# A change to a kernel

A Trainium2 kernel in raw Bass. Each change is traced through the code before it is run; then its result is given, and at the end why.

## The inputs

From the reference program:

~~~python
kernel_name = 'mk_cond_seq_d1_seqx_r4_0988b1'
~~~

The reference program's inputs, by name, type and shape:

~~~text
x: float32 [8, 512, 256]
itok_B_6_14: int32 [8]
L0_cond_ln_g: float32 [256]
L0_cond_ln_b: float32 [256]
L0_cond_subj_emb: float32 [32, 64]
L0_cond_hyp_w1: float32 [64, 128]
L0_cond_hyp_b1: float32 [128]
L0_cond_hyp_w2: float32 [128, 128]
L0_cond_hyp_b2: float32 [128]
L0_cond_sty_w1: float32 [128, 64]
L0_cond_sty_b1: float32 [64]
L0_cond_sty_w2: float32 [64, 512]
L0_cond_sty_b2: float32 [512]
L0_cond_router_w: float32 [256, 8]
L0_cond_exp_w1: float32 [8, 256, 1024]
L0_cond_exp_b1: float32 [8, 1024]
L0_cond_exp_w2: float32 [8, 1024, 256]
L0_cond_exp_b2: float32 [8, 256]
~~~

## The kernel

This version passes the check below. Parts that the changes do not touch are left out, as marked.

~~~python
from contextlib import ExitStack
import concourse.bass as bass
from concourse import mybir
F32 = mybir.dt.float32
F16 = mybir.dt.float16
I32 = mybir.dt.int32
ALU = mybir.AluOpType
ACT = mybir.ActivationFunctionType
AX_X = mybir.AxisListType.X
P = 128
B, T, D = 8, 512, 256
E, FF = 8, 1024
NSUBJ, SE, SH = 32, 64, 128
N = B * T
KD = D // P
FC = FF // P
JB = T // P
NJ = N // P
BP = 4
EP = 32
PARTS = ((0, BP * JB), (BP * JB, NJ))
NBLK = E * NJ
NH = NBLK // P
TILES = (2 * N + E * (P - 1)) // P
ROWS = N + P + 8
HROW = D + E
WSCALE = 64.0
LN_EPS, T_EPS = 1e-5, 1e-8
UNIT = 2 * FF
UNITS = 2 * E
CHUNK = 512
NSLOT = 8
NHG = 4
NQ = UNIT // CHUNK
FIRST = [(0, 0), (0, 2), (0, 1), (0, 3), (1, 0), (1, 1), (1, 2), (1, 3)]
CHUNKS = 2 * E * (UNIT // CHUNK)
# ... lines 37 to 40 left out
P_SW2 = P_SW1 + SH // 2
P_RW = P_SW2 + 2 * D
P_SUBJ = P_RW + KD * EP
P_END = P_SUBJ + SE
C_ID, C_SLOT, C_NEGT, C_SLOTCOL, C_Q, C_DJ, C_DESC, C_TOK2, C_T1024 = 0, 128, 256, 328, 400, 401, 405, 413, 415
C_KEY = C_T1024 + 72
C_LAST = C_KEY + E
C_EPS = C_LAST + NH * E
C_END = C_EPS + 2
def moe_kernel(nc, x, ids, exp_w1, exp_w2, exp_b2, params, consts, consts16, out):
    h_dram = nc.dram_tensor("h_rows", (ROWS, HROW), F32).ap()
    x_v = x.rearrange("b (p j) d -> b p (j d)", j=JB)
    out_v = out[0:N, :].rearrange("(b p j) d -> b p (j d)", b=B, j=JB)
    h_v = h_dram[0:N, 0:D].rearrange("(b p j) d -> b p j d", b=B, j=JB)
# ... lines 55 to 57 left out
    with ExitStack() as ctx:
        def sb(name, shape, dt=F32):
            return ctx.enter_context(nc.sbuf_tensor(name, shape, dt))
        def sem(name):
            return ctx.enter_context(nc.semaphore(name))
# ... lines 63 to 67 left out
        BT = JB * D
# ... lines 69 to 73 left out
        d1, d2, oh1, tm, ex, comb = (wlo32[:, T0 + i * NBLK:T0 + (i + 1) * NBLK] for i in range(6))
        ge = wlo32[:, T0 + 6 * NBLK:T0 + 6 * NBLK + 72 * E]
        sums = wlo32[:, T0 + 9 * NBLK:T0 + 10 * NBLK]
        lgT = [wlo32[:, T0 + 10 * NBLK + i * T:T0 + 10 * NBLK + (i + 1) * T] for i in range(2)]
        stage = sb("stage", [P, NSLOT, CHUNK])
        cst = sb("cst", [P, C_END])
        c16 = sb("c16", [P, 5 * P], F16)
        par_ = sb("par", [P, P_END])
        zero = sb("zero", [P, HROW])
        hid32 = sb("hid32", [P, 2, FF])
        hidhi = sb("hidhi", [P, 2, FF], F16)
        hidlo = sb("hidlo", [P, 2, FF], F16)
        b2row = sb("b2row", [P, E * D])
# ... lines 87 to 104 left out
        tmv = sb("tmv", [P, B * KD, 2])
        tnv = sb("tnv", [P, 8, B * KD])
        hA = sb("hA", [P, B * KD])
        hB = sb("hB", [P, B * KD])
        m8 = sb("m8", [P, 6, NJ])
        selh = sb("selh", [P, NBLK], F16)
        selp = sb("selp", [P, NBLK + 1], F16)
        dsel = sb("dsel", [P, NBLK], F16)
        ne = sb("ne", [P, 12, E])
        nei = sb("nei", [P, 6, E], I32)
        adj = sb("adj", [P, 3, NH])
        ca16 = sb("ca16", [P, NH], F16)
        stcol = sb("stcol", [P, 2 * NH])
        table = sb("table", [P, NH, P + 2], F16)
        rtile = sb("rtile", [P, 2 + 72 + 8], I32)
        etile = sb("etile", [P, 2 + 72 + 8], I32)
        rkf = sb("rkf", [P, 72])
# ... lines 122 to 124 left out
        rj = sb("rj", [P, 2])
        held_gp = sb("held_gp", [1, 2])
        held_ve = sb("held_ve", [1, 1])
        banks = [ctx.enter_context(nc.psum_tensor(f"bank{i}", [P, 512], F32)) for i in range(8)]
# ... lines 129 to 133 left out
        bk_cnt = banks[1]
        bk_pre = banks[2]
        bk_col = banks[3]
        bk_hid = banks[0:2]
        bk_y = banks[2:4]
        bk_g = banks[4]
        bk_tab = banks[6]
        ident = cst[:, C_ID:C_ID + P]
        slotrow = cst[:, C_SLOT:C_SLOT + P]
        desc = cst[:, C_DESC:C_DESC + E]
        qcol = cst[:, C_Q:C_Q + 1]
        upto, ones16, before16, shift16, cross16 = (c16[:, i * P:(i + 1) * P] for i in range(5))
        vcol = par_[:, 0:VEC]
        hw1 = par_[0:SE, P_HW1:P_HW1 + SH]
        hw2 = par_[:, P_HW2:P_HW2 + SH]
        sw1 = par_[:, P_SW1:P_SW1 + SH // 2]
        sw2 = par_[0:SH // 2, P_SW2:P_SW2 + 2 * D]
        rw = par_[:, P_RW:P_RW + KD * EP]
# ... lines 152 to 161 left out
        s_nrm, s_xn, s_tr, s_mc, s_h2 = (sem("token_norm_ready"), sem("x_normalised"), sem("x_transposed"),
                                         sem("modulation_ready"), sem("h_modulated"))
        s_lgt, s_lgs = sem("logits_by_expert"), sem("logits_by_expert_copied")
        s_back, s_log, s_hrow, s_hst = sem("h_rows_transposed"), sem("logits_done"), sem("h_rows_copied"), sem("h_rows_stored")
        s_v, s_gp = sem("vector_chain"), sem("combine_chain")
        s_d, s_exp, s_sum, s_rec = sem("logits_less_max"), sem("router_exp"), sem("combine_sums_ready"), sem("combine_reciprocals_ready")
        s_sel, s_cnt, s_ord, s_perm = sem("selection_ready"), sem("counts_done"), sem("expert_order_ready"), sem("selection_permuted")
        s_ds, s_ccol, s_ca, s_col, s_dp = (sem("selection_steps_ready"), sem("block_counts_done"), sem("block_counts_padded"),
                                           sem("block_starts_done"), sem("prefix_done"))
        s_comb, s_combst = sem("combine_ready"), sem("combine_stored")
        s_whi, s_wlo = sem("w_hi_ready"), sem("w_lo_ready")
        s_rk, s_et = sem("tile_rank_steps"), sem("tile_experts_ready")
        s_step, s_tab, s_tok = sem("slot_steps_ready"), sem("slot_table_done"), sem("slot_tokens_ready")
        s_gh = [sem(f"rows_gathered{i}") for i in range(NHG)]
        s_gt, s_hi, s_lo = sem("tile_transposed"), sem("tile_hi_ready"), sem("tile_lo_ready")
        s_hm, s_relu, s_split = sem("hidden_products"), sem("hidden_relu"), sem("hidden_split")
        s_ym, s_ys, s_yo = sem("y_products"), sem("y_biased"), sem("y_gated")
        s_gate, s_sc = sem("gates_ready"), sem("y_scattered")
        s_held = [sem("gather_waits_carried"), sem("scatter_waits_carried")]
        s_dv = sem("vector_tile_chain")
        def expert_numbers(engine, ap):
            return nc.values_load_multi_w_load_instructions(
                ap, engines=[engine.engine], min_val=0, max_val=E - 1,
                skip_runtime_bounds_check_because="ranks and numbers of the E experts")[1]
        w_bytes = [w[:, :].bitcast(mybir.dt.uint8) for w in (whi, wlo)]
        def weights(w, e, at, n):
            if isinstance(e, int):
                return (whi, wlo)[w][:, e * (2 * UNIT) + at:e * (2 * UNIT) + at + n]
            return w_bytes[w][:, bass.ds(e * (4 * UNIT) + 2 * at, 2 * n)].bitcast(F16)
        def chunk_at(i):
            return FIRST[i] if i < len(FIRST) else (i // NQ, i % NQ)
        def chunks_of(t):
            if t < 3:
                return range(4 + 2 * t, 6 + 2 * t)
            return range(7 + t, min(8 + t, CHUNKS))
        def store_gates(engine, b):
            engine.dma_start(comb_v[b], comb[:, b * JB * E:(b + 1) * JB * E].rearrange("p (j e) -> p j e", e=E)).then_inc(s_combst, 16)
        block = ctx.enter_context(nc.Block())
        @block.sync
        def _(sp_):
            def load_x(b):
                sp_.dma_start(xs[b], x_v[b]).then_inc(s_x[b], 16)
# ... lines 204 to 206 left out
            for b in range(2, B):
                load_x(b)
            sp_.dma_start(c16[:, :], consts16).then_inc(s_cst16, 16)
            for b in range(B):
                sp_.dma_start(out_v[b], x_v[b]).then_inc(s_init, 16)
            sp_.dma_start(b2row[:, :], exp_b2.rearrange("e d -> (e d)").partition_broadcast(P)).then_inc(s_b2, 16)
            for b in range(B):
                sp_.wait_ge(s_hrow, 2 * b + 2)
                sp_.dma_start(h_v[b], hrow[b].rearrange("p (j d) -> p j d", j=JB)).then_inc(s_hst, 16)
            sp_.wait_ge(s_comb, 1)
            for b in range(BP):
                store_gates(sp_, b)
            sp_.wait_ge(s_ord, 1)
            order = expert_numbers(sp_, nei[0:1, 2, :])
            def load_chunk(i):
# ... lines 222 to 239 left out
        def _(gp):
            gp.memset(zero[:, :], 0.0).then_inc(s_zero, 1)
            def normalise(b):
                gp.wait_ge(s_nrm, b // 2 + 1)
                for j in range(JB):
                    at = b * JB + j
                    ins = gp.tensor_scalar(xs[b][:, j * D:(j + 1) * D], xs[b][:, j * D:(j + 1) * D],
                                           lnv[:, 1, at:at + 1], lnv[:, 2, at:at + 1], ALU.mult, ALU.add)
                ins.then_inc(s_xn, 1)
            for b in range(B):
                normalise(b)
            held = [0]
            def link(ins):
                held[0] += 1
                ins.then_inc(s_gp, 1)
                gp.wait_ge(s_gp, held[0])
            def combine(part, j0, j1):
# ... lines 257 to 260 left out
                gp.wait_ge(s_exp, part + 1)
                gp.wait_ge(s_sel, part + 1)
                link(gp.tensor_tensor(ex3, ex3, chosen3, ALU.mult))
                link(gp.tensor_tensor(half, ex3[:, :, 0:4], ex3[:, :, 4:8], ALU.add))
                link(gp.tensor_tensor(quarter, half[:, :, 0:2], half[:, :, 2:4], ALU.add))
                gp.tensor_tensor(m8[:, 4, j0:j1].unsqueeze(2), quarter[:, :, 0:1], quarter[:, :, 1:2], ALU.add).then_inc(s_sum, 1)
                gp.wait_ge(s_rec, part + 1)
                gp.tensor_tensor(comb3, ex3, m8[:, 5, j0:j1].unsqueeze(2).broadcast_to([P, n, E]), ALU.mult).then_inc(s_comb, 1)
            for part in range(2):
                combine(part, *PARTS[part])
            def carry(t, kind):
                if t > 0:
                    gp.wait_ge(s_held[kind], t)
                gp.tensor_tensor(held_gp[:, kind:kind + 1], zero[0:1, 0:1], zero[0:1, 0:1], ALU.add).then_inc(s_held[kind], 1)
            def gather(t):
                gp.wait_ge(s_tok, t + 1)
                if t >= NHG:
                    gp.wait_ge(s_gate, t - NHG + 1)
                carry(t, 0)
                gp.indirect_dma_start(out=hg[:, t % NHG, :], out_offset=None, in_=h_dram,
                                      in_offset=bass.IndirectOffsetOnAxis(ap=tok[:, t:t + 1], axis=0)).then_inc(s_gh[t % NHG], 16)
            def scatter(t):
                if t > 0:
                    gp.wait_ge(s_sc, t * 16)
                gp.wait_ge(s_yo, t + 1)
                carry(t, 1)
                gp.indirect_dma_start(out=out, out_offset=bass.IndirectOffsetOnAxis(ap=tok[:, t:t + 1], axis=0),
                                      in_=yout[:, t % 2, :], in_offset=None, compute_op=ALU.add).then_inc(s_sc, 16)
            gp.wait_ge(s_zero, 1)
            gp.wait_ge(s_hst, 16 * B)
# ... lines 291 to 302 left out
        def _(act):
            act.dma_start(cst[:, :], consts).then_inc(s_cst, 16)
            act.dma_start(idi[:, :], ids.partition_broadcast(NSUBJ)).then_inc(s_ids, 16)
            act.wait_ge(s_cst, 16)
# ... lines 307 to 312 left out
            S = nc.scalar.activation
            def deviation(i):
                act.wait_ge(s_lnv, i + 1)
                at = slice(2 * i * JB, (2 * i + 2) * JB)
                S(lnv[:, 0, at], mv[:, at, 1], ACT.Sqrt, bias=cst[:, C_EPS:C_EPS + 1]).then_inc(s_sd, 1)
            def time_deviation(i):
                act.wait_ge(s_tst, i + 1)
                for k in range(KD):
                    at = slice(2 * i * KD + k, (2 * i + 2) * KD, KD)
                    ins = S(tnv[:, 7, at], tmv[:, at, 1], ACT.Sqrt, bias=cst[:, C_EPS + 1:C_EPS + 2], scale=g2[:, k:k + 1])
                ins.then_inc(s_tsd, 1)
# ... lines 324 to 343 left out
            def modulate(b):
                act.wait_ge(s_tr, 2 * b + 2)
                act.wait_ge(s_mc, b // 2 + 1)
                for k in range(KD):
                    at = b * KD + k
                    S(hT[b][:, k * T:(k + 1) * T], bk_T[at % 5][:, :], ACT.Identity, bias=hB[:, at:at + 1], scale=hA[:, at:at + 1]).then_inc(s_h2, 1)
            def half_rows(b, g):
                act.wait_ge(s_back, 2 * b + g + 1)
                S(hrow[b][:, g * 512:(g + 1) * 512], bk_back[g][:, :], ACT.Copy).then_inc(s_hrow, 1)
            def copy_logits(part):
                act.wait_ge(s_lgt, BP * (part + 1))
                S(lgT[part], bk_log[part][:, 0:T], ACT.Copy).then_inc(s_lgs, 1)
            def router_exp(part, j0, j1):
                act.wait_ge(s_d, part + 1)
                S(ex[:, j0 * E:j1 * E], d1[:, j0 * E:j1 * E], ACT.Exp).then_inc(s_exp, 1)
# ... lines 359 to 394 left out
            def w_hi(i):
                u, q = chunk_at(i)
                act.wait_ge(s_w[i % NSLOT], 16 * (i // NSLOT + 1))
                S(whi[:, u * UNIT + q * CHUNK:u * UNIT + (q + 1) * CHUNK], stage[:, i % NSLOT, :], ACT.Copy, scale=WSCALE).then_inc(s_whi, 1)
            def relu(t, par, half, e):
                act.wait_ge(s_hm, 2 * t + half + 1)
                for c in range(4 * half, 4 * half + 4):
                    ins = S(hid32[:, par, c * P:(c + 1) * P], bk_hid[half][:, (c - 4 * half) * P:(c - 4 * half + 1) * P],
                            ACT.Relu, bias=vcol[:, bass.ds(e * FC + c, 1)], scale=1.0 / WSCALE)
                ins.then_inc(s_relu, 1)
            def tile_hi(t, par):
                act.wait_ge(s_gt, t + 1)
                S(hThi[:, par, :], bk_g[:, 0:D], ACT.Copy).then_inc(s_hi, 1)
            def gate_y(t, par):
                act.wait_ge(s_ys, t + 1)
                if t >= 2:
                    act.wait_ge(s_sc, t * 16 - 16)
                S(yout[:, par, :], ysum[:, par, :], ACT.Copy, scale=gates[:, t:t + 1]).then_inc(s_yo, 1)
            act.wait_ge(s_ord, 1)
            first = expert_numbers(act, nei[0:1, 2, 0:1])
            for i in range(4):
# ... lines 416 to 434 left out
        def _(pe):
            MM = nc.tensor.matmul
            zero16 = zero[:, :].bitcast(F16)
            def warm(n, bank=0):
                for _ in range(n):
                    MM(bk_warm[bank][:, 256:512], zero16[:, 0:P], zero16[:, 0:256], start=True, stop=True)
# ... lines 441 to 449 left out
            def logits(b):
                pe.wait_ge(s_h2, 2 * b + 2 if b < BP else max(2 * b + 2, 12))
                i = b % BP
                for k in range(KD):
                    ins = MM(bk_log[b // BP][EP * i:EP * i + EP, 0:T], rw[:, k * EP:(k + 1) * EP], hT[b][:, k * T:(k + 1) * T],
                             start=(k == 0), stop=(k == KD - 1), tile_position=(0, EP * i))
                ins.then_inc(s_lgt, 1)
            def logits_of_tokens(part):
                pe.wait_ge(s_lgs, part + 1)
                for j in range(JB):
                    ins = nc.tensor.transpose(bk_log[part][:, j * P:(j + 1) * P], lgT[part][:, j * P:(j + 1) * P], ident)
                ins.then_inc(s_log, 1)
# ... lines 462 to 472 left out
            pe.wait_ge(s_hot, 1)
            MM(bk_small[0:SE, 0:B], subj, onehot[:, 1, :], start=True, stop=True).then_inc(s_sty_pe, 1)
            warm(3)
            pe.wait_ge(s_sty_a, 1)
            MM(bk_small[:, B:2 * B], hw1, sT[0:SE, 0, :], start=True, stop=True).then_inc(s_sty_pe, 1)
            warm(3)
            pe.wait_ge(s_sty_a, 2)
            MM(bk_small[:, 2 * B:3 * B], hw2, sT[:, 1, :], start=True, stop=True).then_inc(s_sty_pe, 1)
            warm(3)
            pe.wait_ge(s_sty_a, 3)
            MM(bk_small[0:SH // 2, 3 * B:4 * B], sw1, sT[:, 2, :], start=True, stop=True).then_inc(s_sty_pe, 1)
            warm(3)
            pe.wait_ge(s_sty_a, 4)
# ... lines 486 to 530 left out
            for b in range(5, B):
                for g in range(2):
                    back(b, g)
            pe.wait_ge(s_cst16, 16)
            pe.wait_ge(s_sel, 2)
            MM(bk_cnt[:, 0:NBLK], ones16, selh[:, :], start=True, stop=True).then_inc(s_cnt, 1)
            warm(20, 1)
            pe.wait_ge(s_perm, 1)
            for h in range(NH):
                ins = MM(bk_col[:, h:h + 1], selp[:, 1 + h * P:1 + (h + 1) * P], ones16[:, 0:1], start=True, stop=True)
            ins.then_inc(s_ccol, 1)
            pe.wait_ge(s_ds, 1)
            for h in range(NH):
                ins = MM(bk_pre[:, h * P:(h + 1) * P], dsel[:, h * P:(h + 1) * P], upto, start=True, stop=True)
            ins.then_inc(s_dp, 1)
            pe.wait_ge(s_ca, 1)
            MM(bk_col[:, 4:5], before16, ca16[:, 0:1], start=True, stop=True)
            MM(bk_col[:, 5:6], ones16, ca16[:, 0:1], start=True, stop=False)
            MM(bk_col[:, 5:6], before16, ca16[:, 1:2], start=False, stop=True)
            MM(bk_col[:, 6:7], shift16, ca16[:, 0:1], start=True, stop=True)
            MM(bk_col[:, 7:8], cross16, ca16[:, 0:1], start=True, stop=False)
            MM(bk_col[:, 7:8], shift16, ca16[:, 1:2], start=False, stop=True).then_inc(s_col, 1)
            def slot_table(t, par):
                pe.wait_ge(s_step, t + 1)
                if t > 0:
                    pe.wait_ge(s_tok, t)
                for h in range(NH):
                    ins = MM(bk_tab[:, 0:P + 2], step16[:, par, h, :], table[:, h, :], start=(h == 0), stop=(h == NH - 1))
                ins.then_inc(s_tab, 1)
            def tile_transpose(t):
                pe.wait_ge(s_gh[t % NHG], 16 * (t // NHG + 1))
                for k in range(KD):
                    ins = nc.tensor.transpose(bk_g[:, k * P:(k + 1) * P], hg[:, t % NHG, k * P:(k + 1) * P], ident)
                ins.then_inc(s_gt, 1)
# ... lines 565 to 626 left out
                def tile(u):
                    return u if 0 <= u < TILES else None
# ... lines 629 to 643 left out
        def _(ve):
            links = [0]
            def mark(ins):
                links[0] += 1
                ins.then_inc(s_v, 1)
                return links[0]
            def link(ins):
                ve.wait_ge(s_v, mark(ins))
            V = nc.vector
            ve.wait_ge(s_ids, 16)
            V.tensor_copy(onehot[:, 0, :], idi[:, :]).then_inc(s_v, 1)
            links[0] += 1
            ve.wait_ge(s_cst, 16)
            ve.wait_ge(s_v, links[0])
            V.tensor_scalar(onehot[:, 1, :], onehot[:, 0, :], cst[0:NSUBJ, C_Q:C_Q + 1], None, ALU.is_equal).then_inc(s_hot, 1)
            V.memset(selp[:, 0:1], 0.0)
            V.tensor_copy(table[:, :, P:P + 2], cst[:, C_DJ:C_DJ + 2 * NH].rearrange("p (h c) -> p h c", h=NH))
            V.memset(rtile[:, :], 0)
            link(V.memset(etile[:, :], 0))
            g_k, b_k = vcol[:, V_LNG:V_LNG + KD], vcol[:, V_LNB:V_LNB + KD]
            g_bk, b_bk = (a.unsqueeze(1).broadcast_to([P, 2, KD]) for a in (g_k, b_k))
            def stats(b, j0=0, j1=JB):
                if j0 == 0:
                    ve.wait_ge(s_x[b], 16)
                for j in range(j0, j1):
                    ins = V.bn_stats(bns[:, b * JB + j, :], xs[b][:, j * D:(j + 1) * D])
                return mark(ins)
            def moments(i, done):
                ve.wait_ge(s_v, done)
                ve.memset(held_ve[:, :], 0.0)
                for at in range(2 * i * JB, (2 * i + 2) * JB):
                    ins = V.bn_aggr(mv[:, at, :], bns[:, at, :])
                ins.then_inc(s_lnv, 1)
            def inverse(i):
                at = slice(2 * i * JB, (2 * i + 2) * JB)
                ve.wait_ge(s_sd, i + 1)
                return mark(V.reciprocal(lnv[:, 1, at], lnv[:, 0, at]))
            def shift(i, done):
                at = slice(2 * i * JB, (2 * i + 2) * JB)
                ve.wait_ge(s_v, done)
                V.scalar_tensor_tensor(out=lnv[:, 2, at], in0=mv[:, at, 0], scalar=-1.0, in1=lnv[:, 1, at],
                                       op0=ALU.mult, op1=ALU.mult).then_inc(s_nrm, 1)
            def time_stats(b, k):
                ve.wait_ge(s_tr, b * KD + k + 1)
                return mark(V.bn_stats(tns[:, b * KD + k, :], bk_T[(b * KD + k) % 5][:, :]))
            def time_moments(i, done):
                ve.wait_ge(s_v, done)
                ve.memset(held_ve[:, :], 0.0)
                for at in range(2 * i * KD, (2 * i + 2) * KD):
                    ins = V.bn_aggr(tmv[:, at, :], tns[:, at, :])
                ins.then_inc(s_tst, 1)
            def cols(r, i):
                return tnv[:, r, 2 * i * KD:(2 * i + 2) * KD]
            def pairs(a):
                return a.rearrange("p (b k) -> p b k", k=KD)
            def mean_gained(i):
                ve.wait_ge(s_tst, i + 1)
                return mark(V.tensor_tensor(pairs(cols(1, i)), pairs(tmv[:, 2 * i * KD:(2 * i + 2) * KD, 0]), g_bk, ALU.mult))
            def mean_of_h(i, done):
                ve.wait_ge(s_v, done)
                return mark(V.tensor_tensor(pairs(cols(3, i)), pairs(cols(1, i)), b_bk, ALU.add))
            def less_mean(i, done):
                V.tensor_tensor(pairs(cols(2, i)), pairs(gam[:, 2 * i * KD:(2 * i + 2) * KD]), g_bk, ALU.mult)
                ve.wait_ge(s_v, done)
                return mark(V.tensor_tensor(pairs(cols(5, i)), b_bk, pairs(cols(3, i)), ALU.subtract))
            def less_mean_gam(i, done):
                ve.wait_ge(s_v, done)
                return mark(V.tensor_tensor(cols(6, i), cols(5, i), gam[:, 2 * i * KD:(2 * i + 2) * KD], ALU.mult))
            def time_inverse(i):
                ve.wait_ge(s_tsd, i + 1)
                return mark(V.reciprocal(cols(4, i), cols(7, i)))
            def scales(i, done):
                ve.wait_ge(s_v, done)
                V.tensor_tensor(hA[:, 2 * i * KD:(2 * i + 2) * KD], cols(4, i), cols(2, i), ALU.mult)
                return mark(V.tensor_tensor(cols(0, i), cols(4, i), cols(6, i), ALU.mult))
            def shifts(i, done):
                at = slice(2 * i * KD, (2 * i + 2) * KD)
                ve.wait_ge(s_v, done)
                V.tensor_tensor(hB[:, at], cols(0, i), bet[:, at], ALU.add).then_inc(s_mc, 1)
            def select(part, j0, j1):
                n = j1 - j0
                def over(i):
                    return m8[:, i, j0:j1].unsqueeze(2).broadcast_to([P, n, E])
                ve.wait_ge(s_log, part + 1)
                desc_b = desc.unsqueeze(1).broadcast_to([P, n, E])
                lg4 = bk_log[part][:, 0:T].rearrange("p (j b e) -> p b j e", b=BP, e=EP)[:, :, :, 0:E]
                d1_, d2_, oh1_ = (a[:, j0 * E:j1 * E] for a in (d1, d2, oh1))
                d13, d23, oh13, tm3 = (a[:, j0 * E:j1 * E].rearrange("p (j e) -> p j e", e=E) for a in (d1, d2, oh1, tm))
                m04 = m8[:, 0, j0:j1].rearrange("p (b j) -> p b j", b=BP)
                link(V.tensor_reduce(m04, lg4, AX_X, ALU.max))
                V.tensor_tensor(d1_.rearrange("p (b j e) -> p b j e", b=BP, e=E), lg4, m04.unsqueeze(3).broadcast_to([P, BP, JB, E]),
                                ALU.subtract).then_inc(s_d, 1)
                ve.wait_ge(s_d, part + 1)
                link(V.scalar_tensor_tensor(out=tm3, in0=d13, scalar=0.0, in1=desc_b, op0=ALU.is_ge, op1=ALU.mult))
                link(V.tensor_reduce(m8[:, 1, j0:j1], tm3, AX_X, ALU.max))
                link(V.tensor_tensor(oh13, desc_b, over(1), ALU.is_equal))
                link(V.scalar_tensor_tensor(out=d2_, in0=oh1_, scalar=-3e38, in1=d1_, op0=ALU.mult, op1=ALU.add))
                link(V.tensor_reduce(m8[:, 2, j0:j1], d23, AX_X, ALU.max))
                if part == 1:
                    reciprocal(0, *PARTS[0])
                link(V.tensor_tensor(tm3, d23, over(2), ALU.is_ge))
                link(V.tensor_tensor(d23, tm3, desc_b, ALU.mult))
                link(V.tensor_reduce(m8[:, 3, j0:j1], d23, AX_X, ALU.max))
                link(V.tensor_tensor(tm3, desc_b, over(3), ALU.is_equal))
                V.tensor_tensor(selh[:, :].rearrange("p (e j) -> p j e", e=E)[:, j0:j1, :], tm3, oh13, ALU.add).then_inc(s_sel, 1)
            def reciprocal(part, j0, j1):
                ve.wait_ge(s_sum, part + 1)
                V.reciprocal(m8[:, 5, j0:j1], m8[:, 4, j0:j1]).then_inc(s_rec, 1)
            ve.wait_ge(s_par, 16)
            V.tensor_tensor(g2[:, :], g_k, g_k, ALU.mult).then_inc(s_g2, 1)
            stats(0)
            moments(0, stats(1))
# ... lines 756 to 760 left out
            ve.wait_ge(s_sty_a, 8)
            V.scalar_tensor_tensor(out=sp[:, 0, :], in0=gam[:, :], scalar=-1.0, in1=gam[:, :], op0=ALU.mult, op1=ALU.min).then_inc(s_sty_v, 1)
            moments(1, last)
            stats(4, 0, 2)
            ve.wait_ge(s_exp1, 1)
            V.tensor_scalar(sp[:, 2, :], sp[:, 1, :], 1.0, None, ALU.add).then_inc(s_u1, 1)
            stats(4, 2, 3)
            ve.wait_ge(s_u1, 1)
            n = mark(V.tensor_scalar(sp[:, 4, :], sp[:, 2, :], -1.0, None, ALU.add))
            stats(4, 3, 4)
            ve.wait_ge(s_v, n)
            V.tensor_scalar(sp[:, 5, :], sp[:, 4, :], 0.0, None, ALU.is_equal)
            n = mark(V.tensor_scalar(sp[:, 0, :], sp[:, 4, :], 1e-30, None, ALU.max))
            time_stats(0, 0)
            ve.wait_ge(s_v, n)
            n = mark(V.reciprocal(sp[:, 4, :], sp[:, 0, :]))
            time_stats(0, 1)
            ve.wait_ge(s_v, n)
            ve.wait_ge(s_ln1, 1)
            n = mark(V.tensor_tensor(sp[:, 0, :], sp[:, 3, :], sp[:, 4, :], ALU.mult))
            stats(5, 0, 1)
            ve.wait_ge(s_v, n)
            n = mark(V.tensor_tensor(sp[:, 4, :], sp[:, 0, :], sp[:, 5, :], ALU.add))
            nr = inverse(1)
            time_stats(1, 0)
            ve.wait_ge(s_v, n)
            n = mark(V.tensor_tensor(sp[:, 0, :], sp[:, 4, :], sp[:, 1, :], ALU.mult))
            shift(1, nr)
            last = time_stats(1, 1)
            ve.wait_ge(s_v, n)
            n = mark(V.scalar_tensor_tensor(out=sp[:, 4, :], in0=gam[:, :], scalar=0.0, in1=sp[:, 0, :], op0=ALU.max, op1=ALU.add))
            time_moments(0, last)
            ve.wait_ge(s_v, n)
            gam_done = mark(V.tensor_scalar(gam[:, :], sp[:, 4, :], T_EPS, None, ALU.add))
            n = mean_gained(0)
            stats(5, 1, 2)
            n = mean_of_h(0, n)
            ve.wait_ge(s_v, gam_done)
            n = less_mean(0, n)
            stats(5, 2, 3)
# ... lines 801 to 832 left out
                    last = time_stats(b, k)
            time_moments(3, last)
            less_mean_gam(3, less_mean(3, mean_of_h(3, mean_gained(3))))
            shifts(3, scales(3, time_inverse(3)))
            select(0, *PARTS[0])
            select(1, *PARTS[1])
            ve.wait_ge(s_cnt, 1)
            link(V.tensor_reduce(ne[:, 0, :], bk_cnt[:, 0:NBLK].rearrange("p (e j) -> p e j", e=E), AX_X, ALU.add))
            link(V.scalar_tensor_tensor(out=ne[:, 1, :], in0=ne[:, 0, :], scalar=float(E), in1=cst[:, C_KEY:C_KEY + E], op0=ALU.mult, op1=ALU.add))
            link(V.max(ne[:, 2, :], ne[:, 1, :]))
            V.tensor_copy(nei[:, 0, :], ne[:, 2, :])
            link(V.tensor_scalar(nei[:, 4, :], ne[:, 2, :], float(E * (P - 1)), None, ALU.add))
            V.tensor_single_scalar(nei[:, 1, :], nei[:, 0, :], E - 1, ALU.bitwise_and)
            V.tensor_single_scalar(nei[:, 3, :], nei[:, 0, :], -E, ALU.bitwise_and)
            link(V.tensor_single_scalar(nei[:, 5, :], nei[:, 4, :], -E * P, ALU.bitwise_and))
            V.tensor_single_scalar(nei[:, 2, :], nei[:, 1, :], E - 1, ALU.bitwise_xor).then_inc(s_ord, 1)
            link(V.tensor_tensor(ne[:, 5, :], nei[:, 5, :], nei[:, 3, :], ALU.subtract))
            for h in range(NH):
                ins = V.tensor_tensor_reduce(ne[:, 6 + h, :], ne[:, 5, :], cst[:, C_LAST + h * E:C_LAST + (h + 1) * E], 1.0, 0.0,
                                             ALU.mult, ALU.add, adj[:, 0, h:h + 1])
            link(ins)
            reciprocal(1, *PARTS[1])
            ve.wait_ge(s_ord, 1)
            order = expert_numbers(ve, nei[0:1, 2, :])
            for k in range(E):
                ins = V.tensor_copy(selp[:, 1 + k * NJ:1 + (k + 1) * NJ], selh[:, bass.ds(order[k] * NJ, NJ)])
            ins.then_inc(s_perm, 1)
            ve.wait_ge(s_perm, 1)
            V.tensor_tensor(dsel[:, :], selp[:, 1:NBLK + 1], selp[:, 0:NBLK], ALU.subtract).then_inc(s_ds, 1)
            ve.wait_ge(s_ccol, 1)
            V.tensor_tensor(ca16[:, :], bk_col[:, 0:NH], adj[:, 0, :], ALU.add).then_inc(s_ca, 1)
            ve.wait_ge(s_col, 1)
            link(V.tensor_copy(stcol[:, :], bk_col[:, 4:8]))
            ve.wait_ge(s_dp, 1)
            def slot_steps(t, par):
                for h in range(NH):
                    ins = V.tensor_scalar(step16[:, par, h, :], slotrow, stcol[:, h:h + 1], cst[:, C_NEGT + t:C_NEGT + t + 1],
                                          ALU.subtract, ALU.is_ge)
                ins.then_inc(s_step, 1)
            for h in range(NH):
                ins = V.tensor_scalar(table[:, h, 0:P], bk_pre[:, h * P:(h + 1) * P], stcol[:, NH + h:NH + h + 1], None, ALU.add)
            link(ins)
            slot_steps(0, 0)
            slot_steps(1, 1)
            def tokens_compare(t):
                ve.wait_ge(s_tab, t + 1)
                V.tensor_scalar(junk[:, :], bk_tab[:, 0:P], cst[:, C_SLOTCOL + t:C_SLOTCOL + t + 1], None, ALU.is_le).then_inc(s_dv, 1)
                V.tensor_tensor_reduce(rj[:, :], bk_tab[:, P:P + 2], cst[:, C_TOK2:C_TOK2 + 2], 1.0, 0.0,
                                       ALU.mult, ALU.add, rt[:, t % 2, 1:2]).then_inc(s_dv, 1)
            def tokens_count(par, done):
                ve.wait_ge(s_dv, done)
                V.tensor_reduce(rt[:, par, 0:1], junk[:, :], AX_X, ALU.add).then_inc(s_dv, 1)
            def tokens_place(par, done):
                ve.wait_ge(s_dv, done)
                V.tensor_scalar(rt[:, par, 2:3], rt[:, par, 0:1], float(P), qcol, ALU.is_ge, ALU.mult)
                V.scalar_tensor_tensor(out=rt[:, par, 3:4], in0=rt[:, par, 0:1], scalar=float(JB), in1=rt[:, par, 1:2],
                                       op0=ALU.mult, op1=ALU.add).then_inc(s_dv, 1)
            def tokens_index(t, par, done):
                ve.wait_ge(s_dv, done)
                V.tensor_tensor(tok[:, t:t + 1], rt[:, par, 2:3], rt[:, par, 3:4], ALU.add).then_inc(s_tok, 1)
            def gate(t, e):
                V.tensor_copy(gates[:, t:t + 1], hg[:, t % NHG, bass.ds(e + D, 1)]).then_inc(s_gate, 1)
            def w_lo(i):
                u, q = chunk_at(i)
                at = slice(u * UNIT + q * CHUNK, u * UNIT + (q + 1) * CHUNK)
                ve.wait_ge(s_whi, i + 1)
                V.scalar_tensor_tensor(out=wlo[:, at], in0=stage[:, i % NSLOT, :], scalar=WSCALE, in1=whi[:, at],
                                       op0=ALU.mult, op1=ALU.subtract).then_inc(s_wlo, 1)
            def tile_lo(t, par):
                ve.wait_ge(s_hi, t + 1)
                V.tensor_tensor(hTlo[:, par, :], bk_g[:, 0:D], hThi[:, par, :], ALU.subtract).then_inc(s_lo, 1)
            def split_hi(t, par, half):
                ve.wait_ge(s_relu, 2 * t + half + 1)
                a, b = half * 512, half * 512 + 512
                V.tensor_copy(hidhi[:, par, a:b], hid32[:, par, a:b]).then_inc(s_dv, 1)
            def split_lo(par, half, done):
                a, b = half * 512, half * 512 + 512
                ve.wait_ge(s_dv, done)
                V.tensor_tensor(hidlo[:, par, a:b], hid32[:, par, a:b], hidhi[:, par, a:b], ALU.subtract).then_inc(s_split, 1)
            def bias_y(t, par, e):
                ve.wait_ge(s_ym, 2 * t + 2)
                V.scalar_tensor_tensor(out=ysum[:, par, :], in0=bk_y[par][:, 0:D], scalar=1.0 / WSCALE,
                                       in1=b2row[:, bass.ds(e * D, D)], op0=ALU.mult, op1=ALU.add).then_inc(s_ys, 1)
            ge3 = ge.rearrange("p (t e) -> p t e", e=E)
            def rank_starts():
                link(V.tensor_copy(ne[:, 4, :], nei[:, 5, :]))
                link(V.tensor_tensor_scan(ne[:, 8, :], zero[:, 0:E], ne[:, 4, :], 0.0, ALU.add, ALU.add))
                V.tensor_copy(ne[:, 10, :], nei[:, 2, :])
                link(V.tensor_tensor(ne[:, 9, :], ne[:, 8, :], ne[:, 4, :], ALU.subtract))
                V.tensor_copy(ne[:, 11, 0:1], ne[:, 10, 0:1])
                link(V.tensor_tensor(ne[:, 11, 1:E], ne[:, 10, 1:E], ne[:, 10, 0:E - 1], ALU.subtract))
            def ranks_begun():
                t1024 = cst[:, C_T1024:C_T1024 + 72].unsqueeze(2).broadcast_to([P, 72, E])
                V.tensor_tensor(ge3, t1024, ne[:, 9, :].unsqueeze(1).broadcast_to([P, 72, E]), ALU.is_ge).then_inc(s_rk, 1)
            def rank_of_tiles():
                ve.wait_ge(s_rk, 1)
                V.tensor_reduce(rkf[:, :], ge3, AX_X, ALU.add).then_inc(s_rk, 1)
            def expert_steps():
                ve.wait_ge(s_rk, 2)
                V.tensor_scalar(rtile[:, 2:74], rkf[:, :], -1.0, None, ALU.add)
                V.tensor_tensor(ge3, ge3, ne[:, 11, :].unsqueeze(1).broadcast_to([P, 72, E]), ALU.mult).then_inc(s_rk, 1)
            def expert_of_tiles():
                ve.wait_ge(s_rk, 3)
                V.tensor_reduce(rkf[:, :], ge3, AX_X, ALU.add).then_inc(s_rk, 1)
            def tile_experts():
                ve.wait_ge(s_rk, 4)
                V.tensor_copy(etile[:, 2:74], rkf[:, :]).then_inc(s_et, 1)
            def lookup(t, at):
                tokens_compare(t)
                tokens_count(t % 2, at + 2)
                tokens_place(t % 2, at + 3)
                tokens_index(t, t % 2, at + 4)
                return at + 4
            at = lookup(0, 0)
            slot_steps(2, 0)
            at = lookup(1, at)
            slot_steps(3, 1)
            w_lo(0)
            w_lo(1)
            at = lookup(2, at)
            tile_lo(0, 0)
            w_lo(2)
            w_lo(3)
            slot_steps(4, 0)
            ve.wait_ge(s_b2, 16)
            es = [order[0]] * 6
            for t in range(TILES):
                if t >= 8 and t % 4 == 0:
                    if t == 8:
                        ve.wait_ge(s_et, 1)
                    es = expert_numbers(ve, etile[0:1, t:t + 6])
                par, other = t % 2, 1 - t % 2
# ... lines 965 to 1010 left out
def constants():
# ... lines 1012 to 1016 left out
    t = np.arange(72)
    c[:, C_NEGT:C_NEGT + 72] = -P * t
    c[:, C_SLOTCOL:C_SLOTCOL + 72] = P * t + q[:, None]
    c[:, C_Q] = q
    pair = np.arange(NBLK)
    for i, v in enumerate((pair % NJ // JB, pair % JB)):
        step = np.diff(v, prepend=0)
        for h in range(NH):
            c[:, C_DJ + 2 * h + i] = step[h * P:(h + 1) * P]
    c[:, C_DESC:C_DESC + E] = E - np.arange(E)
    c[:, C_TOK2] = T
    c[:, C_TOK2 + 1] = 1
    c[:, C_T1024:C_T1024 + 72] = E * P * t
    c[:, C_KEY:C_KEY + E] = E - 1 - np.arange(E)
    for k in range(E):
        at = k * NJ + NJ - 1
        c[at % P, C_LAST + at // P * E + k] = 1 / E
    c[:, C_EPS], c[:, C_EPS + 1] = LN_EPS, T_EPS
    c16 = np.zeros((P, 5 * P), np.float16)
    c16[:, 0:P] = q[:, None] <= q
    c16[:, P:2 * P] = 1
    c16[:, 2 * P:3 * P] = q[:, None] < q
    c16[:, 3 * P:4 * P] = q[:, None] == q - 1
    c16[P - 1, 4 * P] = 1
    return c, c16
def parameters(a):
    import numpy as np
    p = np.zeros((P, P_END), np.float32)
    def put(at, m):
        p[:m.shape[0], at:at + m.shape[1]] = m
    def down(v):
        return v.reshape(-1, min(P, v.size)).T
    put(0, down(a["exp_b1"]))
    for at, n in ((V_LNG, "ln_g"), (V_LNB, "ln_b"), (V_HB1, "hyp_b1"), (V_HB2, "hyp_b2"), (V_SB1, "sty_b1"), (V_SB2, "sty_b2"),
                  ):
        put(at, down(a[n]))
    for at, n in ((P_HW1, "hyp_w1"), (P_HW2, "hyp_w2"), (P_SW1, "sty_w1"), (P_SW2, "sty_w2"), (P_SUBJ, "subj_emb")):
        put(at, a[n])
    for k in range(KD):
        put(P_RW + k * EP, a["router_w"][k * P:(k + 1) * P])
    return p
def kernel(**inputs):
# ... lines 1059 to 1066 left out
    for name in ("x", "itok_B_6_14", "exp_w1", "exp_w2", "exp_b2", "params", "consts", "consts16"):
        arrays[f"in_{name}"] = a[name]
        args.append(nc.dram_tensor(f"in_{name}", a[name].shape, mybir.dt.from_np(a[name].dtype), kind="ExternalInput").ap())
    args.append(nc.dram_tensor("out_rows", (ROWS, D), F32, kind="ExternalOutput").ap())
# ... lines 1071 to 1074 left out
~~~

## The check

Each version is built for the chip and then run in the instruction-level simulator with its race detector on. The run must end, and the outputs must be finite and agree with the reference within bounds. A version can fail by a data race, a semaphore race, a deadlock, NaN or inf, wrong values, a read of memory that it has not written, or a refusal by the build. The simulator fills memory that was never written with NaN and refuses most reads of bytes that still belong to an earlier tile. The race detector takes semaphore waits and drains, with what follows from them, as order. Queue order serves between TensorE's matmuls and transposes, except in the row-tile case below; on another engine it does not order a compute instruction's write after an earlier compute instruction's read, whatever the distance. It also counts as data races, when nothing orders them, two engines on one PSUM bank and 32-partition quadrant, reads included; two matmuls from different row tiles of one tiling mode into one bank and quadrant; and two Pool instructions in which different Q7 cores both read or both write the same 16 partitions, the cores being counted from each operand's start partition. A wait on an engine's compute instruction covers its earlier compute instructions. Most reads of SBUF or PSUM bytes last written under another tensor's name are refused, padding included.

## Change 1, to the kernel above

~~~diff
--- before.py
+++ after.py
@@ -44,8 +44,9 @@
 P_END = P_SUBJ + SE
 C_ID, C_SLOT, C_NEGT, C_SLOTCOL, C_Q, C_DJ, C_DESC, C_TOK2, C_T1024 = 0, 128, 256, 328, 400, 401, 405, 413, 415
 C_KEY = C_T1024 + 72
-C_LAST = C_KEY + E
-C_EPS = C_LAST + NH * E
+C_OF = C_KEY + E
+C_FIRST = C_OF + NH * E
+C_EPS = C_FIRST + NH * E
 C_END = C_EPS + 2
 def moe_kernel(nc, x, ids, exp_w1, exp_w2, exp_b2, params, consts, consts16, out):
     h_dram = nc.dram_tensor("h_rows", (ROWS, HROW), F32).ap()
@@ -77,7 +78,7 @@
         lgT = [wlo32[:, T0 + 10 * NBLK + i * T:T0 + 10 * NBLK + (i + 1) * T] for i in range(2)]
         stage = sb("stage", [P, NSLOT, CHUNK])
         cst = sb("cst", [P, C_END])
-        c16 = sb("c16", [P, 5 * P], F16)
+        c16 = sb("c16", [P, 4 * P], F16)
         par_ = sb("par", [P, P_END])
         zero = sb("zero", [P, HROW])
         hid32 = sb("hid32", [P, 2, FF])
@@ -108,11 +109,12 @@
         hB = sb("hB", [P, B * KD])
         m8 = sb("m8", [P, 6, NJ])
         selh = sb("selh", [P, NBLK], F16)
-        selp = sb("selp", [P, NBLK + 1], F16)
         dsel = sb("dsel", [P, NBLK], F16)
         ne = sb("ne", [P, 12, E])
-        nei = sb("nei", [P, 6, E], I32)
-        adj = sb("adj", [P, 3, NH])
+        nei = sb("nei", [P, 8, E], I32)
+        ee = sb("ee", [P, 5, E, E])
+        es8 = sb("es8", [P, 8, E])
+        scol = sb("scol", [P, 2 * NH])
         ca16 = sb("ca16", [P, NH], F16)
         stcol = sb("stcol", [P, 2 * NH])
         table = sb("table", [P, NH, P + 2], F16)
@@ -142,7 +144,7 @@
         slotrow = cst[:, C_SLOT:C_SLOT + P]
         desc = cst[:, C_DESC:C_DESC + E]
         qcol = cst[:, C_Q:C_Q + 1]
-        upto, ones16, before16, shift16, cross16 = (c16[:, i * P:(i + 1) * P] for i in range(5))
+        upto, ones16, before16, shift16 = (c16[:, i * P:(i + 1) * P] for i in range(4))
         vcol = par_[:, 0:VEC]
         hw1 = par_[0:SE, P_HW1:P_HW1 + SH]
         hw2 = par_[:, P_HW2:P_HW2 + SH]
@@ -165,12 +167,13 @@
         s_back, s_log, s_hrow, s_hst = sem("h_rows_transposed"), sem("logits_done"), sem("h_rows_copied"), sem("h_rows_stored")
         s_v, s_gp = sem("vector_chain"), sem("combine_chain")
         s_d, s_exp, s_sum, s_rec = sem("logits_less_max"), sem("router_exp"), sem("combine_sums_ready"), sem("combine_reciprocals_ready")
-        s_sel, s_cnt, s_ord, s_perm = sem("selection_ready"), sem("counts_done"), sem("expert_order_ready"), sem("selection_permuted")
-        s_ds, s_ccol, s_ca, s_col, s_dp = (sem("selection_steps_ready"), sem("block_counts_done"), sem("block_counts_padded"),
-                                           sem("block_starts_done"), sem("prefix_done"))
+        s_sel, s_cnt, s_ord = sem("selection_ready"), sem("counts_done"), sem("expert_order_ready")
+        s_ds, s_ccol, s_ca, s_col, s_dp = (sem("selection_steps_ready"), sem("block_counts_done"), sem("block_counts_copied"),
+                                           sem("block_prefixes_done"), sem("prefix_done"))
         s_comb, s_combst = sem("combine_ready"), sem("combine_stored")
         s_whi, s_wlo = sem("w_hi_ready"), sem("w_lo_ready")
         s_rk, s_et = sem("tile_rank_steps"), sem("tile_experts_ready")
+        s_tbl = sem("slot_differences_ready")
         s_step, s_tab, s_tok = sem("slot_steps_ready"), sem("slot_table_done"), sem("slot_tokens_ready")
         s_gh = [sem(f"rows_gathered{i}") for i in range(NHG)]
         s_gt, s_hi, s_lo = sem("tile_transposed"), sem("tile_hi_ready"), sem("tile_lo_ready")
@@ -534,23 +537,22 @@
             pe.wait_ge(s_cst16, 16)
             pe.wait_ge(s_sel, 2)
             MM(bk_cnt[:, 0:NBLK], ones16, selh[:, :], start=True, stop=True).then_inc(s_cnt, 1)
-            warm(20, 1)
-            pe.wait_ge(s_perm, 1)
             for h in range(NH):
-                ins = MM(bk_col[:, h:h + 1], selp[:, 1 + h * P:1 + (h + 1) * P], ones16[:, 0:1], start=True, stop=True)
+                ins = MM(bk_col[:, h:h + 1], selh[:, h * P:(h + 1) * P], ones16[:, 0:1], start=True, stop=True)
             ins.then_inc(s_ccol, 1)
+            pe.wait_ge(s_ca, 1)
+            for h in range(NH):
+                MM(bk_col[:, 4 + h:5 + h], before16, ca16[:, h:h + 1], start=True, stop=True)
+                ins = MM(bk_col[:, 6 + h:7 + h], shift16, ca16[:, h:h + 1], start=True, stop=True)
+            ins.then_inc(s_col, 1)
+            warm(10, 1)
             pe.wait_ge(s_ds, 1)
             for h in range(NH):
                 ins = MM(bk_pre[:, h * P:(h + 1) * P], dsel[:, h * P:(h + 1) * P], upto, start=True, stop=True)
             ins.then_inc(s_dp, 1)
-            pe.wait_ge(s_ca, 1)
-            MM(bk_col[:, 4:5], before16, ca16[:, 0:1], start=True, stop=True)
-            MM(bk_col[:, 5:6], ones16, ca16[:, 0:1], start=True, stop=False)
-            MM(bk_col[:, 5:6], before16, ca16[:, 1:2], start=False, stop=True)
-            MM(bk_col[:, 6:7], shift16, ca16[:, 0:1], start=True, stop=True)
-            MM(bk_col[:, 7:8], cross16, ca16[:, 0:1], start=True, stop=False)
-            MM(bk_col[:, 7:8], shift16, ca16[:, 1:2], start=False, stop=True).then_inc(s_col, 1)
             def slot_table(t, par):
+                if t == 0:
+                    pe.wait_ge(s_tbl, 1)
                 pe.wait_ge(s_step, t + 1)
                 if t > 0:
                     pe.wait_ge(s_tok, t)
@@ -656,7 +658,6 @@
             ve.wait_ge(s_cst, 16)
             ve.wait_ge(s_v, links[0])
             V.tensor_scalar(onehot[:, 1, :], onehot[:, 0, :], cst[0:NSUBJ, C_Q:C_Q + 1], None, ALU.is_equal).then_inc(s_hot, 1)
-            V.memset(selp[:, 0:1], 0.0)
             V.tensor_copy(table[:, :, P:P + 2], cst[:, C_DJ:C_DJ + 2 * NH].rearrange("p (h c) -> p h c", h=NH))
             V.memset(rtile[:, :], 0)
             link(V.memset(etile[:, :], 0))
@@ -836,48 +837,85 @@
             shifts(3, scales(3, time_inverse(3)))
             select(0, *PARTS[0])
             select(1, *PARTS[1])
+            sel3 = selh[:, :].rearrange("p (e j) -> p e j", e=E)
+            dsel3 = dsel[:, :].rearrange("p (e j) -> p e j", e=E)
+            V.tensor_tensor(dsel3[:, :, 1:NJ], sel3[:, :, 1:NJ], sel3[:, :, 0:NJ - 1], ALU.subtract)
+            cnt, key, keys, less, padcnt, rank, start, gap = (es8[:, i, :] for i in range(8))
+            above, starts, prev, last_of, gap_of = (ee[:, i, :, :] for i in range(5))
+            def by_row(a):
+                return a.unsqueeze(2).broadcast_to([P, E, E])
+            def by_column(a):
+                return a.unsqueeze(1).broadcast_to([P, E, E])
             ve.wait_ge(s_cnt, 1)
-            link(V.tensor_reduce(ne[:, 0, :], bk_cnt[:, 0:NBLK].rearrange("p (e j) -> p e j", e=E), AX_X, ALU.add))
-            link(V.scalar_tensor_tensor(out=ne[:, 1, :], in0=ne[:, 0, :], scalar=float(E), in1=cst[:, C_KEY:C_KEY + E], op0=ALU.mult, op1=ALU.add))
-            link(V.max(ne[:, 2, :], ne[:, 1, :]))
-            V.tensor_copy(nei[:, 0, :], ne[:, 2, :])
-            link(V.tensor_scalar(nei[:, 4, :], ne[:, 2, :], float(E * (P - 1)), None, ALU.add))
-            V.tensor_single_scalar(nei[:, 1, :], nei[:, 0, :], E - 1, ALU.bitwise_and)
-            V.tensor_single_scalar(nei[:, 3, :], nei[:, 0, :], -E, ALU.bitwise_and)
-            link(V.tensor_single_scalar(nei[:, 5, :], nei[:, 4, :], -E * P, ALU.bitwise_and))
+            cnt3 = bk_cnt[:, 0:NBLK].rearrange("p (e j) -> p e j", e=E)
+            link(V.tensor_reduce(cnt, cnt3, AX_X, ALU.add))
+            n = mark(V.scalar_tensor_tensor(out=key, in0=cnt, scalar=float(E), in1=cst[:, C_KEY:C_KEY + E], op0=ALU.mult, op1=ALU.add))
+            n_less = mark(V.tensor_tensor(less, cnt3[:, :, NJ - 1], cnt, ALU.subtract))
+            ve.wait_ge(s_ccol, 1)
+            V.tensor_copy(ca16[:, :], bk_col[:, 0:NH]).then_inc(s_ca, 1)
+            ve.wait_ge(s_v, n)
+            n_max = mark(V.max(keys, key))
+            n_above = mark(V.tensor_tensor(above, by_column(key), by_row(key), ALU.is_gt))
+            n_up = mark(V.tensor_scalar(nei[:, 4, :], key, float(E * (P - 1)), None, ALU.add))
+            ve.wait_ge(s_v, n_max)
+            n_int = mark(V.tensor_copy(nei[:, 0, :], keys))
+            ve.wait_ge(s_v, n_above)
+            n_rank = mark(V.tensor_reduce(rank, above, AX_X, ALU.add))
+            ve.wait_ge(s_v, n_up)
+            n_pad = mark(V.tensor_single_scalar(nei[:, 5, :], nei[:, 4, :], -E * P, ALU.bitwise_and))
+            ve.wait_ge(s_v, n_int)
+            n_low = mark(V.tensor_single_scalar(nei[:, 1, :], nei[:, 0, :], E - 1, ALU.bitwise_and))
+            ve.wait_ge(s_v, n_pad)
+            n_starts = mark(V.tensor_tensor(starts, above, by_column(nei[:, 5, :]), ALU.mult))
+            ve.wait_ge(s_v, n_rank)
+            n_prev = mark(V.scalar_tensor_tensor(out=prev, in0=by_column(rank), scalar=1.0, in1=by_row(rank), op0=ALU.add, op1=ALU.is_equal))
+            ve.wait_ge(s_v, n_low)
             V.tensor_single_scalar(nei[:, 2, :], nei[:, 1, :], E - 1, ALU.bitwise_xor).then_inc(s_ord, 1)
-            link(V.tensor_tensor(ne[:, 5, :], nei[:, 5, :], nei[:, 3, :], ALU.subtract))
+            ve.wait_ge(s_v, n_starts)
+            n_start = mark(V.tensor_reduce(start, starts, AX_X, ALU.add))
+            ve.wait_ge(s_v, n_prev)
+            n_last = mark(V.tensor_tensor(last_of, prev, by_column(sel3[:, :, NJ - 1]), ALU.mult))
+            ve.wait_ge(s_v, n_less)
+            n_pc = mark(V.scalar_tensor_tensor(out=padcnt, in0=nei[:, 5, :], scalar=1.0 / E, in1=less, op0=ALU.mult, op1=ALU.add))
+            ve.wait_ge(s_v, n_start)
             for h in range(NH):
-                ins = V.tensor_tensor_reduce(ne[:, 6 + h, :], ne[:, 5, :], cst[:, C_LAST + h * E:C_LAST + (h + 1) * E], 1.0, 0.0,
-                                             ALU.mult, ALU.add, adj[:, 0, h:h + 1])
-            link(ins)
+                ins = V.tensor_tensor_reduce(ne[:, 6 + h, :], start, cst[:, C_OF + h * E:C_OF + (h + 1) * E], 1.0, 0.0,
+                                             ALU.mult, ALU.add, scol[:, h:h + 1])
+            n_of = mark(ins)
+            ve.wait_ge(s_v, n_last)
+            n = mark(V.tensor_reduce(gap, last_of, AX_X, ALU.add))
+            ve.wait_ge(s_v, n_pc)
+            n_gap = mark(V.tensor_tensor(gap_of, prev, by_column(padcnt), ALU.mult))
+            ve.wait_ge(s_v, n)
+            V.tensor_tensor(dsel3[:, :, 0], sel3[:, :, 0], gap, ALU.subtract).then_inc(s_ds, 1)
             reciprocal(1, *PARTS[1])
-            ve.wait_ge(s_ord, 1)
-            order = expert_numbers(ve, nei[0:1, 2, :])
-            for k in range(E):
-                ins = V.tensor_copy(selp[:, 1 + k * NJ:1 + (k + 1) * NJ], selh[:, bass.ds(order[k] * NJ, NJ)])
-            ins.then_inc(s_perm, 1)
-            ve.wait_ge(s_perm, 1)
-            V.tensor_tensor(dsel[:, :], selp[:, 1:NBLK + 1], selp[:, 0:NBLK], ALU.subtract).then_inc(s_ds, 1)
-            ve.wait_ge(s_ccol, 1)
-            V.tensor_tensor(ca16[:, :], bk_col[:, 0:NH], adj[:, 0, :], ALU.add).then_inc(s_ca, 1)
             ve.wait_ge(s_col, 1)
-            link(V.tensor_copy(stcol[:, :], bk_col[:, 4:8]))
-            ve.wait_ge(s_dp, 1)
+            ve.wait_ge(s_v, n_of)
+            n_st = mark(V.tensor_tensor(stcol[:, 0:NH], bk_col[:, 4:4 + NH], scol[:, 0:NH], ALU.add))
+            ve.wait_ge(s_v, n_gap)
+            n = mark(V.tensor_reduce(ne[:, 5, :], gap_of, AX_X, ALU.add))
+            ve.wait_ge(s_v, n_st)
             def slot_steps(t, par):
                 for h in range(NH):
                     ins = V.tensor_scalar(step16[:, par, h, :], slotrow, stcol[:, h:h + 1], cst[:, C_NEGT + t:C_NEGT + t + 1],
                                           ALU.subtract, ALU.is_ge)
                 ins.then_inc(s_step, 1)
+            slot_steps(0, 0)
+            ve.wait_ge(s_v, n)
+            for h in range(NH):
+                ins = V.tensor_tensor_reduce(ne[:, 6 + h, :], ne[:, 5, :], cst[:, C_FIRST + h * E:C_FIRST + (h + 1) * E], 1.0, 0.0,
+                                             ALU.mult, ALU.add, scol[:, NH + h:NH + h + 1])
+            link(ins)
+            link(V.tensor_tensor(stcol[:, NH:2 * NH], bk_col[:, 4 + NH:4 + 2 * NH], scol[:, NH:2 * NH], ALU.add))
+            ve.wait_ge(s_dp, 1)
             for h in range(NH):
                 ins = V.tensor_scalar(table[:, h, 0:P], bk_pre[:, h * P:(h + 1) * P], stcol[:, NH + h:NH + h + 1], None, ALU.add)
-            link(ins)
-            slot_steps(0, 0)
+            ins.then_inc(s_tbl, 1)
             slot_steps(1, 1)
             def tokens_compare(t):
                 ve.wait_ge(s_tab, t + 1)
                 V.tensor_scalar(junk[:, :], bk_tab[:, 0:P], cst[:, C_SLOTCOL + t:C_SLOTCOL + t + 1], None, ALU.is_le).then_inc(s_dv, 1)
-                V.tensor_tensor_reduce(rj[:, :], bk_tab[:, P:P + 2], cst[:, C_TOK2:C_TOK2 + 2], 1.0, 0.0,
+                V.tensor_tensor_reduce(rj[:, :], bk_tab[:, P:P + 2], cst[:, C_TOK2:C_TOK2 + 2], 1.0, float((B - 1) * T + JB - 1),
                                        ALU.mult, ALU.add, rt[:, t % 2, 1:2]).then_inc(s_dv, 1)
             def tokens_count(par, done):
                 ve.wait_ge(s_dv, done)
@@ -915,7 +953,9 @@
                                        in1=b2row[:, bass.ds(e * D, D)], op0=ALU.mult, op1=ALU.add).then_inc(s_ys, 1)
             ge3 = ge.rearrange("p (t e) -> p t e", e=E)
             def rank_starts():
-                link(V.tensor_copy(ne[:, 4, :], nei[:, 5, :]))
+                link(V.tensor_scalar(nei[:, 6, :], keys, float(E * (P - 1)), None, ALU.add))
+                link(V.tensor_single_scalar(nei[:, 7, :], nei[:, 6, :], -E * P, ALU.bitwise_and))
+                link(V.tensor_copy(ne[:, 4, :], nei[:, 7, :]))
                 link(V.tensor_tensor_scan(ne[:, 8, :], zero[:, 0:E], ne[:, 4, :], 0.0, ALU.add, ALU.add))
                 V.tensor_copy(ne[:, 10, :], nei[:, 2, :])
                 link(V.tensor_tensor(ne[:, 9, :], ne[:, 8, :], ne[:, 4, :], ALU.subtract))
@@ -947,6 +987,7 @@
             slot_steps(2, 0)
             at = lookup(1, at)
             slot_steps(3, 1)
+            first = expert_numbers(ve, nei[0:1, 2, 0:1])
             w_lo(0)
             w_lo(1)
             at = lookup(2, at)
@@ -955,7 +996,7 @@
             w_lo(3)
             slot_steps(4, 0)
             ve.wait_ge(s_b2, 16)
-            es = [order[0]] * 6
+            es = [first[0]] * 6
             for t in range(TILES):
                 if t >= 8 and t % 4 == 0:
                     if t == 8:
@@ -1020,7 +1061,7 @@
     c[:, C_Q] = q
     pair = np.arange(NBLK)
     for i, v in enumerate((pair % NJ // JB, pair % JB)):
-        step = np.diff(v, prepend=0)
+        step = np.diff(v, prepend=v[-1])
         for h in range(NH):
             c[:, C_DJ + 2 * h + i] = step[h * P:(h + 1) * P]
     c[:, C_DESC:C_DESC + E] = E - np.arange(E)
@@ -1028,16 +1069,18 @@
     c[:, C_TOK2 + 1] = 1
     c[:, C_T1024:C_T1024 + 72] = E * P * t
     c[:, C_KEY:C_KEY + E] = E - 1 - np.arange(E)
-    for k in range(E):
-        at = k * NJ + NJ - 1
-        c[at % P, C_LAST + at // P * E + k] = 1 / E
+    for h in range(NH):
+        of = (h * P + q) // NJ
+        c[q, C_OF + h * E + of] = 1 / E
+        first = q % NJ == 0
+        c[q[first], C_FIRST + h * E + of[first]] = 1
     c[:, C_EPS], c[:, C_EPS + 1] = LN_EPS, T_EPS
-    c16 = np.zeros((P, 5 * P), np.float16)
+    c16 = np.zeros((P, 4 * P), np.float16)
     c16[:, 0:P] = q[:, None] <= q
     c16[:, P:2 * P] = 1
-    c16[:, 2 * P:3 * P] = q[:, None] < q
-    c16[:, 3 * P:4 * P] = q[:, None] == q - 1
-    c16[P - 1, 4 * P] = 1
+    same = q[:, None] // NJ == q // NJ
+    c16[:, 2 * P:3 * P] = same & (q[:, None] < q)
+    c16[:, 3 * P:4 * P] = same & (q[:, None] == q - 1)
     return c, c16
 def parameters(a):
     import numpy as np
~~~

### Trace

1. The hunks, in order.
- Constants: C_LAST goes, C_OF and C_FIRST (NH*E columns each) come, so `cst` grows by 16 columns.
- `c16` shrinks to 4*P. `cross16`, `selp` and `adj` go. `nei` gets 8 rows; `ee`, `es8` and `scol` are new.
- s_perm goes and s_tbl comes.
- PE: bk_col products now read `selh` directly, the s_ca products move ahead of the s_ds wait, and warm(10, 1) follows them. slot_table(0) waits s_tbl.
- DVE setup: the memset of selp goes.
- DVE: a new rank and gap computation. `dsel` is built in two writes, `stcol` in two halves, and slot_steps(0, 0) comes before the table.
- tokens_compare: the reduce seed becomes (B-1)*T+JB-1 = 3587.
- rank_starts recomputes padding from `keys` in nei rows 6 and 7.
- `first` replaces order[0], and constants() is reworked.

2. Space. `ee` is 5*64*4 = 1280 bytes, `es8` is 256, `scol` 16, `nei` +64, `cst` +64. `selp` gives back 514, `c16` 256 and `adj` 24. Net growth is under 1 KiB, so no sum is formed.

3. PE order after selection. NBLK = 8*32 = 256 and NH = 2. PE waits `s_sel` 2, writes bank 1 columns 0:256, then bank 3 columns 0:2 from `selh[:, h*P:(h+1)*P]`. Both halves of `selh` are finished by s_sel = 2, so PE reads completed data. DVE reads bank 3 only after `ve.wait_ge(s_ccol, 1)`, and PE writes columns 4..7 only after `pe.wait_ge(s_ca, 1)`, whose increment sits on the DVE copy. That pair is ordered both ways.

4. The removed s_perm wait. It used to hold bank 3 until DVE had passed reciprocal(1), which reached back to router_exp(1) on ACT. Could an older ACT reader of banks 2 or 3 be exposed? The names bk_T, bk_back, bk_log, bk_small and bk_warm are assigned in lines left out. For the same reason the bank hit by warm(10, 1), which runs beside the DVE reads of bk_col, cannot be placed. This stays undecided.

5. First new DVE instruction. select(1) ends with
`V.tensor_tensor(selh[:, :].rearrange(...)[:, j0:j1, :], tm3, oh13, ALU.add).then_inc(s_sel, 1)`
with j0, j1 = 16, 32. Then come two Python views and
`V.tensor_tensor(dsel3[:, :, 1:NJ], sel3[:, :, 1:NJ], sel3[:, :, 0:NJ - 1], ALU.subtract)`.
It reads j = 1..31 and j = 0..30 of every expert. For expert 0 that includes columns 16..31 of `selh`, just written.

6. Does a wait lie between the two? The last link in select(1) is on `tm3`, before the selh write, and the selh write raises s_sel rather than s_v. No `ve.wait_ge(s_sel, 2)` is printed. `ve.wait_ge(s_cnt, 1)`, which would carry PE's s_sel wait back, comes only after the dsel write. Before the change it preceded every DVE read of `selh`: the copies into selp.

7. Might queue order serve? The Trainium skill's VectorE page says that the drain does not make a same-engine read-after-write safe: with no semaphore between consecutive ops, a copy of the tail of a freshly written tile saw its last columns stale. The surrounding code behaves accordingly: `d1_` is written with then_inc(s_d) and followed at once by `ve.wait_ge(s_d, part + 1)`. Part 0 of `selh` is covered by the later link waits of select(1); part 1 is not. The read of `selh` therefore races with its write on every schedule.

8. Rest of the DVE chain. key -> keys and above wait n; nei[4] -> nei[5] waits n_up; rank -> prev waits n_rank; start -> scol products wait n_start; last_of waits n_prev; padcnt waits n_less and, through later s_v values, n_pad. gap_of waits n_pc, the reduce into ne[5] waits n_gap, and `dsel3[:, :, 0]` waits n. Each mark's number equals the s_v count at its completion, so these dependencies are closed. The later reads of sel3 come after s_cnt, hence after s_sel = 2.

9. Operands. `less` takes one PSUM input, as do both stcol adds and the table add. Outputs are SBUF. V.max works on 8 elements.

10. Table and step order. slot_steps(0, 0) raises s_step before the table is complete; could PE read it early? `if t == 0: pe.wait_ge(s_tbl, 1)` closes it, since s_tbl sits on the last table write.

11. Values. The start of a pair is the padded start of its expert plus earlier counts in the group: C_OF carries 1/E and before16 is masked by `same`. The step at an expert's first pair is pad - cnt + last, exactly `padcnt` of the expert one rank earlier, and at most 127+128 = 255, exact in F16. For the rank 0 expert `prev` is all zero, so the step is 0. C_DJ now starts each expert at v - v[-1], giving -(7*512+7) over the first one, with b-step 512 and j-step 1. After the first expert the sum is short by 7*512+7 = 3591.

12. Correction to step 11: v for j is `pair % JB` with JB = 4, so v[-1] = 3 and the shortfall is 7*512+3 = 3587, which the seed float((B-1)*T+JB-1) restores. The numbers agree.

13. rank_starts uses `keys`, complete long before, and rows 6 and 7 are written and linked before being read. `first` reads nei row 2 after the s_col wait. PE reached that point by way of s_ca, which DVE raised before writing row 2, so s_col does not cover it. Later s_v waits do: the row 2 write precedes n_start in the queue, and a wait on an engine's compute instruction covers its earlier compute instructions.

14. Weighing. The arithmetic and the later links hold up. The bank question of step 4 is open but only possible. The unordered pair of step 5 is in plain view, adjacent on the Vector queue, and independent of timing. The forecast is a data race on `selh` between the last write of select(1) and the first dsel subtraction, ahead of any check of values.

Verdict before the run: it fails with a data race (chance of passing: 4 in 100).

### Result

The version failed with a data race.

~~~text
RaceCondition: Single-core race (core 0)
READ(selh) without proper synchronization with prior op WRITE(selh) which is DVE instruction #190, but this READ is only synchronized with DVE instructions through #189.
Prior Instruction I-19128 : DVE TensorTensor wait:S[vector_chain]>=91 out=[dt.float16@selh_set+16:[[256, 128], [1, 16], [32, 8]]] in=[dt.float32@wlo_set+13184:[[16384, 128], [1, 128]], dt.float32@wlo_set+12928:[[16384, 128], [1, 128]]] op=AluOpType.add  update:S[selection_ready]++1
Current Instruction I-19129 : DVE TensorTensor out=[dt.float16@dsel_set+1:[[256, 128], [32, 8], [1, 31]]] in=[dt.float16@selh_set+1:[[256, 128], [32, 8], [1, 31]], dt.float16@selh_set:[[256, 128], [32, 8], [1, 31]]] op=AluOpType.subtract 
~~~

## Trying a fix

Steps 5 to 7 of the trace found this fault. The prior WRITE(selh) is DVE instruction #190, select(1)'s closing add, which raises selection_ready; the READ is the first dsel subtraction, ordered only through #189. A `s_sel` wait at count 2, placed before that subtraction, supplies the missing order.

~~~diff
--- before.py
+++ after.py
@@ -840,4 +840,5 @@
             sel3 = selh[:, :].rearrange("p (e j) -> p e j", e=E)
             dsel3 = dsel[:, :].rearrange("p (e j) -> p e j", e=E)
+            ve.wait_ge(s_sel, 2)
             V.tensor_tensor(dsel3[:, :, 1:NJ], sel3[:, :, 1:NJ], sel3[:, :, 0:NJ - 1], ALU.subtract)
             cnt, key, keys, less, padcnt, rank, start, gap = (es8[:, i, :] for i in range(8))
~~~

Both increments of `s_sel` come from selection writes earlier on the Vector queue, so the count 2 is reachable and covers both parts of `selh`, with no deadlock and no added space. The later links and the table arithmetic hold when recounted. What remains is a bank conflict that the first message may hide: `warm(10, 1)` beside the reads of `bk_col`, or an older reader of banks 2 and 3 in lines left out. A pass is likely. Chance of passing: 85 in 100.

The patched version passed the check.

The pass confirms the missing wait as the fault and shows no conflict from `warm(10, 1)` or an older bank reader in the simulator; the patched version was not run on a chip. The patch cures the fault and keeps the change whole. It gives up no legitimate overlap, since the subtraction needs the completed `selh`. Moving `ve.wait_ge(s_cnt, 1)` above the subtraction would also order it, but would hold it for PE's counts too.

## Why change 1 failed

The rule comes from the Trainium skill's VectorE page: the drain does not make a same-engine read-after-write safe. Before the change, `ve.wait_ge(s_cnt, 1)` protected the Vector reads of `selh`, because PE raises `s_cnt` only after `pe.wait_ge(s_sel, 2)`. A chip run of the failing version could likewise read bytes of `selh` from before the selection write and place tokens wrongly; that was not run for this kernel.

The trace in hindsight. The forecast was right, and by the real cause; steps 5 to 7 decided it. Step 11 is false in "short by 7*512+7 = 3591": with JB = 4 the last j is 3, so it is 7*512+3 = 3587, as step 12 corrects. The shortfall holds from the first pair on, so "After the first expert" is too narrow. Step 4 left the bank assignments open; the patched version keeps that order and passes, so the checker finds no conflict there. The same pass supports steps 8 to 13 in the simulator, with 7*512+3 in place of both uses of 7*512+7 in step 11.

To carry over. When a new Vector read of a buffer is placed ahead of an existing cross-engine wait, check whether that wait was what ordered the read after the last Vector write, and whether a semaphore raised by that write, or by a later Vector instruction, is still waited on before the read, directly or through another engine.
